# A change to a kernel

A Trainium2 kernel in raw Bass. Each change is traced through the code before it is run; then its result is given, and at the end why.

## The inputs

From the reference program:

~~~python
kernel_name = 'mk_xattn_ffn_d1_seqx_r8_18c863'
~~~

The reference program's inputs, by name, type and shape:

~~~text
x: float32 [8, 128, 512]
ctx_4096: float32 [8, 128, 512]
mask_1x1xSxS2_bk0: bool [1, 1, 128, 128]
L0_xattn_Wq: float32 [512, 4096]
L0_xattn_Wk: float32 [512, 1024]
L0_xattn_Wv: float32 [512, 1024]
L0_xattn_Wo: float32 [4096, 512]
L0_ffn_w1: float32 [1376, 512]
L0_ffn_w2: float32 [1376, 512]
L0_ffn_w3: float32 [512, 1376]
~~~

## The kernel

This version passes the check below. Parts that the changes do not touch are left out, as marked.

~~~python
import numpy as np
import concourse.bass as bass
import concourse.mybir as mybir
B, S, D = 8, 128, 512
TOK = B * S
KT = D // 128
NKV, G, DH = 8, 4, 128
NQ = NKV * G
HID = 1376
HT = -(-HID // 128)
HLAST = HID - 128 * (HT - 1)
BLK = 64
# ... lines 13 to 20 left out
def nf4_constants():
    code = np.array(NF4_CODE, np.float32)
    bounds = (code[:-1] + code[1:]) * np.float32(0.5)
    steps = []
    for i in range(15):
        d = np.float32(code[i + 1] - code[i])
        for c in (d, np.nextafter(d, np.float32(9)), np.nextafter(d, np.float32(-9))):
            if np.float32(code[i] + c) == code[i + 1]:
# ... lines 29 to 32 left out
def build(nc, x_d, ctx_t, wk_d, wv_d, wq_d, wo_d, nf_first, nf_rest, mask_t, table_d, out_d):
    from contextlib import ExitStack
# ... lines 35 to 37 left out
    ctx = ExitStack()
    with ctx:
        def sem(name):
            return ctx.enter_context(nc.semaphore(name))
        def sb(name, shape, dt=f32, where=ctx):
            return where.enter_context(nc.sbuf_tensor(name, shape, dt))
        y = sb("y", [128, B, D])
        tab = sb("tab", [128, 3, 128])
        mt8 = sb("mt8", [128, S], u8)
# ... lines 47 to 54 stand in the diff
        mv = sb("mv", [128, B, 2])
        veps = sb("veps", [128, B])
        half_neg = sb("half_neg", [128, B])
        guess = sb("guess", [128, B])
        corr = sb("corr", [128, B])
        rstd = sb("rstd", [128, B])
        nfv = sb("nfv", [128, CH])
# ... lines 62 to 69 left out
        with ExitStack() as start:
            early = sb("early", [128, 8, 512], f32, start)
        with ExitStack() as down:
# ... lines 73 to 75 left out
        with ExitStack() as ffn:
            hh = sb("hh", [128, HT, TOK], f32r, ffn)
            hl = sb("hl", [128, HT, TOK], f32r, ffn)
            with ExitStack() as down:
# ... lines 80 to 85 left out
        vcur = sb("vcur", [128, B, DH + 1])
        sw = sb("sw", [128, 2, 512])
        eb = sb("eb", [128, 2, 512])
        qT = sb("qT", [128, 2, G, 512])
        wqh = sb("wqh", [128, G, KT, 128], f32r)
        wql = sb("wql", [128, G, KT, 128], f32r)
        with ExitStack() as kv_phase:
# ... lines 93 to 95 left out
            wcl1 = sb("wcl1", [128, KT, 512], f32r, kv_phase)
        wch, wcl = [wch0, wch1], [wcl0, wcl1]
        woh0 = sb("woh0", [128, G, D], f32r)
        wol0 = sb("wol0", [128, G, D], f32r)
        ath = sb("ath", [128, 4, 512], f32r)
        atl = sb("atl", [128, 4, 512], f32r)
        vst = sb("vst", [128, 4, 512])
# ... lines 103 to 110 stand in the diff
        vs_d = nc.dram_tensor("vs_scratch", (NKV, 2, 128, B // 2, DH), f32, kind="Internal").ap()
        dq12 = nc.dram_tensor("dq12_scratch", (128, 2 * NFW), f32, kind="Internal").ap()
        dq3 = nc.dram_tensor("dq3_scratch", (128, NFW), f32, kind="Internal").ap()
        bank = [ctx.enter_context(nc.psum_tensor(f"bank{i}", [128, 512], f32)) for i in range(5)]
        avp = ctx.enter_context(nc.psum_tensor("avp", [128, 2, 512], f32))
        trp = ctx.enter_context(nc.psum_tensor("trp", [128, 512], f32))
        prj, prj2, lgp = [bank[0], bank[1]], [bank[2], bank[3]], bank[4]
        trg = [trp, lgp]
        tab_in, mask_in, x_in = sem("tab_in"), sem("mask_in"), sem("x_in")
        piece_in = [sem(f"piece_in{i}") for i in range(4)]
        early_in = [sem(f"early_in{i}") for i in range(8)]
        piece_hi, piece_lo, piece_lo_dve = sem("piece_hi"), sem("piece_lo"), sem("piece_lo_dve")
        k_out = [sem(f"k_out{i}") for i in range(8)]
        v_out = [sem(f"v_out{i}") for i in range(4)]
        k_in = [sem("k_in0"), sem("k_in1")]
        v_in = [sem("v_in0"), sem("v_in1")]
        nf_in, nf_step, nf_above, nf_out = sem("nf_in"), sem("nf_step"), sem("nf_above"), sem("nf_out")
# ... lines 128 to 135 stand in the diff
        av_done, recip_done, an_done = sem("av_done"), sem("recip_done"), sem("an_done")
        at_done, at_hi, at_lo = sem("at_done"), sem("at_hi"), sem("at_lo")
        out_done, y_done = sem("out_done"), sem("y_done")
        wt_done, wt_hi, wt_lo = sem("wt_done"), sem("wt_hi"), sem("wt_lo")
        gate_done, silu_done, h_done, h_hi, h_lo = (sem("gate_done"), sem("silu_done"), sem("h_done"), sem("h_hi"),
                                                    sem("h_lo"))
        mask_step = sem("mask_step")
        down_done, final_done, stored = sem("down_done"), sem("final_done"), sem("stored")
        block = ctx.enter_context(nc.Block())
        def wait(eng, what, value):
            if not isinstance(value, int) or value > 0:
                eng.wait_ge(what, value)
        NSTEP = NKV * B
        NUNIT = NKV * 2 * G
        AHEAD = 6
        def unit_parts(u):
            return u // 8, u % 8 // 4, u % 4
# ... lines 153 to 158 stand in the diff
                wait(eng, piece_lo_dve, n // 2)
            else:
                eng.wait_ge(piece_lo, n - WO0 // 2)
        def source(n):
            if 4 <= n < 12:
                return early[:, n - 4, :], early_in[n - 4], 16
            return stage[:, n % 4, :], piece_in[n % 4], 16 * (1 if n < 4 else n // 4 - 1)
# ... lines 166 to 174 left out
        UNITS = [(0, 0), (1, 0), (0, 1), (1, 1)] + [(t, half) for t in range(2, HT) for half in range(2)]
# ... lines 176 to 183 left out
        def first_query(v):
            return {8: 0, 10: 1, 12: 2, 13: 3, 14: 4, 15: 5}.get(v)
# ... lines 186 to 192 left out
        def wt_bank(n):
            return prj[n % 2] if n < 2 else trg[n % 2]
        def xt_bank(b):
            return prj[b % 2][:, :] if b < 4 else avp[:, b % 2, :]
        @block.sync
        def _(sp):
            def piece(n, src, slot):
                split(sp, n - 3)
                sp.dma_start(stage[:, slot, :], src).then_inc(piece_in[slot], 16)
            def first_piece(n):
                table, back = [(ctx_t, 0), (wk_d, 4), (ctx_t, 4), (wk_d, 8), (wv_d, 16), (wv_d, 16), (wq_d, WQ0)][n // 4]
                if n >= 12:
                    split(sp, n - 3 if n >= 16 else n - 11)
                dst, arrived, _ = source(n)
                sp.dma_start(dst, table[n - back]).then_inc(arrived, 16)
            def nf_load(src, c):
                wait(sp, nf_above, 15 * c)
                sp.dma_start(nfv[:, :], src).then_inc(nf_in, 16)
# ... lines 211 to 216 stand in the diff
                sp.dma_start(ks_d[4 * c + kvl, half], qT[:, u % 8 // 4, u % 4, :]).then_inc(k_out[u % 8], 16)
            for n in range(12):
                first_piece(n)
            sp.dma_start(mt8[:, :], mask_t).then_inc(mask_in, 16)
            sp.dma_start(tab[:, :, :], table_d).then_inc(tab_in, 16)
            for n in range(12, 16):
                first_piece(n)
            sp.dma_start(y[:, :, :], x_d.rearrange("b s d -> s b d")).then_inc(x_in, 16)
# ... lines 225 to 236 stand in the diff
                if v == 4:
                    nf_load(nf_first[:, CH:2 * CH], 1)
                if v == 5:
                    nf_store(dq3[:, 0:CH], 0)
                    for n in range(28, 32):
                        piece(n, wo_d[n - WO0], n % 4)
                if v == 8:
                    for i in range(8):
                        wait(sp, k_out[i], 32)
                    for i in range(4):
                        wait(sp, v_out[i], 16)
                    wait(sp, consts, 2)
                    sp.dma_start(kcur[:, 0, :], ks_d[0, 0]).then_inc(k_in[0], 16)
                    sp.dma_start(vcur[:, 0:4, 0:DH], vs_d[0, 0]).then_inc(v_in[0], 16)
                c, b = v // B, v % B
# ... lines 252 to 257 stand in the diff
                kv, i = p // 8, p % 8
                if kv < NKV - 1:
                    src = wq_d[(kv + 1) * 4 + i] if i < 4 else wo_d[(kv + 1) * 4 + i - 4]
# ... lines 261 to 286 stand in the diff
                        weights_in(n)
                nf_load(nf_first[:, 3 * CH:4 * CH] if last else nf_rest[:, kv * CH:(kv + 1) * CH], kv + 3)
            def weights_in(n):
                if n < 4:
                    split(sp, 8 * NKV + 24)
                wait(sp, wt_done, n - 3)
                col = (n % 2) * NFW + (n // 2) * D
                sp.dma_start(stage[:, n % 4, :], dq12[:, col:col + D]).then_inc(piece_in[n % 4], 16)
            sp.dma_start(kcur[:, 1, :], ks_d[0, 1]).then_inc(k_in[1], 16)
            sp.dma_start(vcur[:, 4:8, 0:DH], vs_d[0, 1]).then_inc(v_in[1], 16)
            for p in range(3):
                head_piece(p)
# ... lines 299 to 302 left out
            wait(sp, nf_out, 16 * 10)
# ... lines 304 to 310 left out
            wait(sp, nf_out, 16 * 12)
            w3v = dq3[:, 0:4 * HID].rearrange("p (i h) -> p i h", i=4)
            for n in range(HT):
                m = 2 * HT + n
                cols = 128 if n < HT - 1 else HLAST
                wait(sp, wt_done, m - 3)
                sp.dma_start(stage[:, m % 4, :].rearrange("p (i h) -> p i h", i=4)[:, :, 0:cols],
                             w3v[:, :, n * 128:n * 128 + cols]).then_inc(piece_in[m % 4], 16)
            for b in range(B):
                wait(sp, final_done, b + 1)
                sp.dma_start(out_d[b], y[:, b, :]).then_inc(stored, 16)
            wait(sp, stored, 16 * B)
        @block.tensor
        def _(pe):
# ... lines 325 to 330 left out
                return last
            def transpose4(out, src, p=128):
                for i in range(4):
                    last = nc.tensor.transpose(out[0:p, i * 128:(i + 1) * 128], src(i), tab[:, 2, :])
                return last
            def q_unit(u):
# ... lines 337 to 343 stand in the diff
                    nc.tensor.matmul(o, wqh[:, g, k, :], xl[:, k, cs], start=False, stop=False)
                    last = nc.tensor.matmul(o, wql[:, g, k, :], xh[:, k, cs], start=False, stop=k == KT - 1)
                last.then_inc(proj_done, 1)
            def out_unit(j):
                kv, b = j // B, j % B
                if b == 0:
                    split(pe, 8 * kv + 32)
                pe.wait_ge(at_lo, j + 1)
                wait(pe, y_done, j - 1)
                o, slot = prj2[j % 2][:, :], j % 4
                wh, wl = woh[kv % 2], wol[kv % 2]
                for g in range(G):
                    ah, al = ath[:, slot, g * 128:(g + 1) * 128], atl[:, slot, g * 128:(g + 1) * 128]
# ... lines 357 to 359 left out
                last.then_inc(out_done, 1)
            for u in range(NK):
                c, half, kvl = u // 8, u % 8 // 4, u % 4
                if u == 0:
                    split(pe, 8)
                if u == 4:
# ... lines 366 to 372 stand in the diff
                if u == 0:
                    pe.wait_ge(masks, 1)
                    pe.wait_ge(consts, 1)
                    nc.tensor.matmul(trp[:, 0:S], ones[:, :], maskf[:, :], start=True, stop=True)\
                        .then_inc(mask_count, 1)
                if 6 <= u < 14:
                    i = u - 6
                    pe.wait_ge(xn_done, i + 1)
                    wait(pe, xt_lo, i)
                    if i == 0:
                        pe.wait_ge(masks, 2)
                        pe.wait_ge(tab_in, 16)
                    transpose4(trp, lambda k: nrm[:, i % 2, k * 128:(k + 1) * 128]).then_inc(xt_done, 1)
            for v in range(16):
# ... lines 387 to 389 left out
                wait(pe, v_copied, v - 1)
# ... lines 391 to 393 left out
                u = first_query(v)
                if u is not None:
                    pe.wait_ge(xt_lo, 8)
                    q_unit(u)
            def logits(j):
                kv, h, s = j // B, j % B // 4, j % 4
                if s == 0:
                    pe.wait_ge(roped, NK + 8 * kv + 4 * h + 4)
                    pe.wait_ge(k_in[h], 16 * kv + 16)
                wait(pe, weights_done, j)
                nc.tensor.matmul(lgp[:, :], kcur[:, h, s * 128:(s + 1) * 128],
                                 qT[:, h, :, s * 128:(s + 1) * 128], start=True, stop=True).then_inc(logits_done, 1)
            def weighted_values(j):
# ... lines 407 to 410 left out
                wait(pe, an_done, j)
                for g in range(G):
                    av = nc.tensor.matmul(avp[:, g // 2, (g % 2) * (DH + 1):(g % 2 + 1) * (DH + 1)],
                                          eb[:, b % 2, g * 128:(g + 1) * 128], vcur[:, b, :],
                                          start=True, stop=True)
                av.then_inc(av_done, 1)
            def head(kv):
                last = kv == NKV - 1
                for b in range(B):
                    j = 8 * kv + b
                    weighted_values(j)
                    if j + AHEAD < NUNIT:
                        q_unit(j + AHEAD)
# ... lines 424 to 426 left out
                    wait(pe, at_lo, j)
                    transpose4(trp, lambda g: nrm[:, b % 2, g * 128:(g + 1) * 128]).then_inc(at_done, 1)
                    if j > 0:
                        out_unit(j - 1)
                    if last and b in (3, 4):
                        weight_transposes(b - 3)
                    if last and b in (5, 6):
                        token_transposes(2 * b - 10)
                        token_transposes(2 * b - 9)
# ... lines 436 to 442 stand in the diff
                    pe.wait_ge(weights_done, NKV * B)
                else:
                    pe.wait_ge(wt_lo, n - 1)
                transpose4(wt_bank(n), lambda k: stage[:, n % 4, k * 128:(k + 1) * 128]).then_inc(wt_done, 1)
            def token_transposes(b):
                pe.wait_ge(xn_done, B + b + 1)
# ... lines 449 to 454 left out
                transpose4(xt_bank(b), lambda k: sw[:, b % 2, k * 128:(k + 1) * 128]).then_inc(xt_done, 1)
# ... lines 456 to 459 left out
            def hidden(n, w):
                t, half = UNITS[n]
                cs = slice(half * 512, (half + 1) * 512)
                if w == 0:
                    pe.wait_ge(wt_lo, 2 * t + 2)
                    if n in (0, 2):
                        pe.wait_ge(xt_lo, B + 4 * (half + 1))
                    wait(pe, h_done, n - 1)
                return three((prj, prj2)[w][n % 2][:, :],
# ... lines 469 to 485 left out
            for n in range(2, len(UNITS)):
                t, half = UNITS[n]
                if n > 3 and half == 0 and t < HT - 1:
# ... lines 489 to 492 left out
            def w3_transposes(n):
# ... lines 494 to 496 left out
                wait(pe, wt_lo, m - 1)
# ... lines 498 to 504 left out
            outs = [prj[0], prj[1], prj2[0], prj2[1]]
# ... lines 506 to 518 left out
                pe.wait_ge(final_done, b - 3)
                for n in range(HT):
                    last = down(b, n, outs[b - 4][:, :])
                last.then_inc(down_done, 1)
        @block.scalar
        def _(act):
            def nf_above_bound(c, i):
# ... lines 526 to 536 stand in the diff
                if n < 36:
                    hi = woh0[:, slot, :] if n < 32 else flat(wqh[:, slot, :, :])
                    act.wait_ge(*((vproj_done, 8) if n < 32 else (proj_done, NK + 5 + slot)))
                else:
                    kv = (n - 32) // 8
                    if n % 8 < 4:
                        hi = flat(wqh[:, slot, :, :])
                        act.wait_ge(proj_done, NK + 8 * kv + 5 + slot)
                    else:
                        hi = woh[(kv + 1) % 2][:, slot, :]
                        act.wait_ge(*((out_done, 8 * kv) if kv > 0 else (vproj_done, 16)))
                nc.scalar.activation(hi, stage[:, slot, :], ACT.Copy).then_inc(piece_hi, 1)
# ... lines 549 to 555 stand in the diff
                    nc.scalar.activation(xh[:, :, i * 128:(i + 1) * 128],
                                         trp[:, :].rearrange("p (k t) -> p k t", k=KT), ACT.Copy).then_inc(xt_hi, 1)
                if u == 0:
                    act.wait_ge(consts, 3)
                for i in nf_keys(u):
                    nf_above_bound(0, i)
            for v in range(16):
                act.wait_ge(vproj_done, v + 1)
                wait(act, v_out[v % 4], 16 * (v // 4))
                nc.scalar.activation(vst[:, v % 4, :], prj2[v % 2][:, :], ACT.Copy).then_inc(v_copied, 1)
# ... lines 566 to 574 stand in the diff
                    high(28 + v - 9)
            def weights(j):
                act.wait_ge(logits_done, j + 1)
                nc.scalar.activation(lgp[:, :], lgp[:, :], ACT.Tanh, scale=MULT / CAP).then_inc(tanh_done, 1)
                act.wait_ge(tanh_done, j + 1)
                nc.scalar.activation(lgp[:, :], lgp[:, :], ACT.Exp, scale=CAP).then_inc(exp_done, 1)
            def head(kv):
                last = kv == NKV - 1
                for b in range(B):
                    j = 8 * kv + b
                    bounds = nf_head(b, last)
                    for i in bounds[0:1]:
# ... lines 587 to 594 stand in the diff
                    wait(act, out_done, j - 3)
                    nc.scalar.activation(ath[:, j % 4, :], trp[:, :], ACT.Copy).then_inc(at_hi, 1)
                    for i in bounds[1:]:
                        nf_above_bound(kv + 2, i)
                    if last and b == 5:
                        weight_hi(0)
                        weight_hi(1)
# ... lines 602 to 606 left out
            def weight_hi(n):
# ... lines 608 to 610 left out
                nc.scalar.activation(wgh[:, n // 2 % 2, n % 2, :, :],
                                     wt_bank(n)[:, :].rearrange("p (k h) -> p k h", k=KT), ACT.Copy).then_inc(wt_hi, 1)
            def token_hi(b):
                act.wait_ge(xt_done, B + b + 1)
                nc.scalar.activation(xh[:, :, b * 128:(b + 1) * 128],
                                     xt_bank(b).rearrange("p (k t) -> p k t", k=KT), ACT.Copy).then_inc(xt_hi, 1)
            def silu(n):
                act.wait_ge(gate_done, n + 1)
                wait(act, h_done, n - 1)
                nc.scalar.activation(sg[:, n % 2, :], prj[n % 2][:, :], ACT.Silu).then_inc(silu_done, 1)
# ... lines 621 to 628 left out
            for n in range(len(UNITS)):
                t, half = UNITS[n]
# ... lines 631 to 636 left out
                if n > 3 and half == 0 and t < HT - 1:
# ... lines 638 to 643 left out
            for n in range(HT):
                m = 2 * HT + n
                p = 128 if n < HT - 1 else HLAST
                act.wait_ge(wt_done, m + 1)
                if n == 0:
                    act.wait_ge(gate_done, 2 * HT)
                nc.scalar.activation(w3h[0:p, n, :].rearrange("h (a r q) -> h a q r", a=2, q=2),
                                     trg[m % 2][0:p, :].rearrange("h (a q r) -> h a q r", a=2, q=2), ACT.Copy)\
                    .then_inc(wt_hi, 1)
        @block.vector
# ... lines 654 to 661 stand in the diff
                return ap.rearrange("p (b o) -> p b o", o=1).to_broadcast([128, CH // BLK, BLK])
            def nf(c, i):
                if i == 0:
                    dve.wait_ge(nf_in, 16 * c + 16)
                if i > 0 or not isinstance(c, int) or c > 0:
                    dve.wait_ge(nf_step, NF_STEPS * c + i)
                if i == 0:
                    op = nc.vector.tensor_reduce(nfm[:, :], blocks(nfv[:, :]), axis=AX.X, op=ALU.max,
                                                 apply_absolute_value=True)
                elif i == 1:
                    op = nc.vector.scalar_tensor_tensor(nfg[:, :], nfm[:, :], 0.0, nfm[:, :], ALU.is_equal, ALU.add)
                elif i == 2:
                    op = nc.vector.reciprocal(nfr[:, :], nfg[:, :])
                elif i == 3:
                    op = nc.vector.tensor_tensor(blocks(nfv[:, :]), blocks(nfv[:, :]), spread(nfr[:, :]), ALU.mult)
                else:
                    b = i - 4
                    dve.wait_ge(nf_above, 15 * c + b + 1)
                    if b == 0:
                        if not isinstance(c, int) or c > 0:
                            dve.wait_ge(nf_out, 16 * c)
                        op = nc.vector.tensor_scalar(nfa[:, :], nfp[:, 0, :], STEPS[0], NF4_CODE[0], ALU.mult, ALU.add)
                    else:
# ... lines 685 to 695 stand in the diff
                last = nc.vector.memset(bnd[:, i:i + 1], -BOUNDS[i])
            last.then_inc(consts, 1)
            nc.vector.memset(half_neg[:, :], -0.5).then_inc(consts, 1)
            def first_piece(n):
                src, arrived, value = source(n)
                hi, lo = parts(n)
                if n == 16:
                    dve.wait_ge(proj_done, 8)
                if n == 20:
                    dve.wait_ge(proj_done, 16)
                dve.wait_ge(arrived, value)
                nc.vector.tensor_copy(hi, src).then_inc(piece_hi, 1)
                if n % 2:
                    dve.wait_ge(piece_hi, n + 1)
                    nc.vector.tensor_tensor(lo, src, as_f32(hi), ALU.subtract).then_inc(piece_lo_dve, 1)
            for n in range(12):
                first_piece(n)
            dve.wait_ge(mask_in, 16)
            nc.vector.tensor_copy(maskf[:, :], mt8[:, :]).then_inc(masks, 1)
            dve.wait_ge(mask_count, 1)
            dve.wait_ge(tab_in, 16)
            nc.vector.tensor_scalar(nomask[:, :], trp[:, 0:S], 0.5, None, ALU.is_lt).then_inc(mask_step, 1)
# ... lines 718 to 725 stand in the diff
                last.then_inc(ln_step, 1)
                dve.wait_ge(ln_step, 6 * k + 1)
                for b in tokens:
                    last = nc.vector.bn_aggr(mv[:, b, :], stat[:, b, :])
                last.then_inc(ln_step, 1)
                dve.wait_ge(ln_step, 6 * k + 2)
                bs = slice(tokens[0], tokens[-1] + 1)
                nc.vector.tensor_scalar(veps[:, bs], mv[:, bs, 1], EPS, None, ALU.add).then_inc(ln_var, 1)
            def ln_rstd(k, tokens):
                bs = slice(tokens[0], tokens[-1] + 1)
                dve.wait_ge(ln_guess, k + 1)
                nc.vector.tensor_tensor(corr[:, bs], guess[:, bs], guess[:, bs], ALU.mult).then_inc(ln_step, 1)
                dve.wait_ge(ln_step, 6 * k + 3)
                nc.vector.tensor_tensor(corr[:, bs], corr[:, bs], veps[:, bs], ALU.mult).then_inc(ln_step, 1)
                dve.wait_ge(ln_step, 6 * k + 4)
                nc.vector.tensor_scalar(corr[:, bs], corr[:, bs], -0.5, 1.5, ALU.mult, ALU.add).then_inc(ln_step, 1)
                dve.wait_ge(ln_step, 6 * k + 5)
                nc.vector.tensor_tensor(rstd[:, bs], guess[:, bs], corr[:, bs], ALU.mult).then_inc(ln_step, 1)
# ... lines 744 to 746 left out
                ln_rstd(k, tokens)
            def normalise(b, to):
                nc.vector.tensor_scalar(to[:, b % 2, :], y[:, b, :], mv[:, b, 0:1], rstd[:, b:b + 1],
                                        ALU.subtract, ALU.mult).then_inc(xn_done, 1)
            def token_lo(b, round, src):
                dve.wait_ge(xt_hi, 8 * round + b + 1)
                ts = slice(b * 128, (b + 1) * 128)
# ... lines 754 to 762 stand in the diff
                if u == 1:
                    dve.wait_ge(x_in, 16)
                    for b in range(4):
                        nc.vector.bn_stats(stat[:, b, :], y[:, b, :])
                if u == 2:
                    ln_moments(0, range(B), 4)
                if u == 3:
# ... lines 770 to 778 left out
                if 8 <= u < 12:
                    first_piece(u + 8)
# ... lines 781 to 785 left out
            for n in range(20, 24):
                first_piece(n)
            for v in range(16):
                if v < 4:
                    first_piece(24 + v)
                if v == 6:
                    for i in range(3):
                        nf(1, i)
                chunk, bounds = nf_values(v)
                for i in bounds[0:1]:
# ... lines 796 to 804 stand in the diff
                dve.wait_ge(exp_done, j + 1)
                wait(dve, av_done, j - 1)
                nc.vector.tensor_tensor(eb[:, j % 2, :].rearrange("p (g t) -> p g t", g=G),
                                        lgp[:, :].rearrange("p (g t) -> p g t", g=G),
                                        maskf[:, :].rearrange("p (o t) -> p o t", o=1).to_broadcast([128, G, S]),
                                        ALU.mult).then_inc(weights_done, 1)
            def add_out(unit):
                dve.wait_ge(out_done, unit + 1)
                nc.vector.tensor_tensor(y[:, unit % 8, :], prj2[unit % 2][:, :], y[:, unit % 8, :], ALU.add)\
                    .then_inc(y_done, 1)
            def head(kv):
                last = kv == NKV - 1
                for b in range(B):
# ... lines 818 to 820 left out
                    dve.wait_ge(av_done, j + 1)
                    nc.vector.reciprocal(rs[:, :].rearrange("p (a c) -> p a c", a=2),
                                         avp[:, :, DH:2 * (DH + 1):DH + 1]).then_inc(recip_done, 1)
                    dve.wait_ge(recip_done, j + 1)
                    nc.vector.tensor_tensor(
                        nrm[:, b % 2, :].rearrange("p (a c d) -> p a c d", a=2, c=2),
                        avp[:, :, 0:2 * (DH + 1)].rearrange("p a (c d) -> p a c d", c=2)[:, :, :, 0:DH],
                        rs[:, :].rearrange("p (a c o) -> p a c o", a=2, c=2).to_broadcast([128, 2, 2, DH]),
                        ALU.mult).then_inc(an_done, 1)
                    bounds = nf_head(b, last)
                    before = max(1, len(bounds) - 1)
                    for i in bounds[:before]:
                        nf(kv + 2, 4 + i)
                    if b == 0:
                        for i in range(3):
# ... lines 836 to 845 stand in the diff
                    nc.vector.tensor_tensor(atl[:, j % 4, :], trp[:, :], as_f32(ath[:, j % 4, :]),
                                            ALU.subtract).then_inc(at_lo, 1)
                    if j + 2 < NSTEP:
# ... lines 849 to 854 stand in the diff
                    if last and b == 5:
                        weight_lo(0)
                        weight_lo(1)
                        dve.wait_ge(y_done, NSTEP - 4)
                        ln_moments(2, range(2, 4))
                        for i in range(2):
                            token_lo(i, 1, xt_bank(i))
                        ln_rstd(2, range(2, 4))
                        normalise(2, sw)
                        normalise(3, sw)
# ... lines 865 to 879 left out
            normalise(4, sw)
            normalise(5, sw)
# ... lines 882 to 886 left out
            for b in range(4, 6):
                token_lo(b, 1, xt_bank(b))
                normalise(b + 2, sw)
            def hidden(n):
                t, half = UNITS[n]
                dve.wait_ge(silu_done, n + 1)
                wait(dve, h_lo, n - 1)
                nc.vector.tensor_tensor(hf[:, n % 2, :], prj2[n % 2][:, :], sg[:, n % 2, :], ALU.mult)\
                    .then_inc(h_done, 1)
                dve.wait_ge(h_done, n + 1)
                nc.vector.tensor_copy(hh[:, t, half * 512:(half + 1) * 512], hf[:, n % 2, :]).then_inc(h_hi, 1)
            for n in range(len(UNITS)):
                t, half = UNITS[n]
# ... lines 900 to 905 left out
                if n > 3 and half == 0 and t < HT - 1:
# ... lines 907 to 923 left out
            outs = [prj[0], prj[1], prj2[0], prj2[1]]
            for b in range(B):
                dve.wait_ge(down_done, b + 1)
                nc.vector.tensor_tensor(y[:, b, :], outs[b % 4][:, :], y[:, b, :], ALU.add).then_inc(final_done, 1)
        @block.gpsimd
        def _(pool):
            def low(slot, hi, lo, n):
                pool.wait_ge(piece_hi, n + 1)
# ... lines 932 to 945 stand in the diff
                nc.gpsimd.tensor_tensor(lo, source(n)[0], hi.bitcast(f32), ALU.subtract).then_inc(piece_lo, 1)
            def power(k, tokens):
                pool.wait_ge(ln_var, k + 1)
                bs = slice(tokens[0], tokens[-1] + 1)
                nc.gpsimd.tensor_tensor(guess[:, bs], veps[:, bs], half_neg[:, bs], ALU.pow).then_inc(ln_guess, 1)
            def nf_scale(c, i, what, by):
                pool.wait_ge(nf_step, NF_STEPS * c + i)
                blocks = what[:, :].rearrange("p (b e) -> p b e", e=BLK)
                nc.gpsimd.tensor_tensor(blocks, blocks, by[:, :].rearrange("p (b o) -> p b o", o=1)
# ... lines 955 to 963 stand in the diff
                    power(0, range(B))
                if u in (8, 10):
                    first_low(u + 8)
            for n in range(20, 28, 2):
                first_low(n)
            nf_scale(0, 19, nfa, nfm)
# ... lines 970 to 977 stand in the diff
                    for n in (28 + u - 1, 29 + u - 1):
                        low(n % 4, woh0[:, n % 4, :], wol0[:, n % 4, :], n)
            def head(kv):
                last = kv == NKV - 1
                for b in range(B):
                    j, slot = 8 * kv + b, b % 4
# ... lines 984 to 986 left out
                    if not last and b < 4:
                        low(slot, flat(wqh[:, slot, :, :]), flat(wql[:, slot, :, :]), 32 + j)
                    elif not last:
                        low(slot, woh[(kv + 1) % 2][:, slot, :], wol[(kv + 1) % 2][:, slot, :], 32 + j)
                    if j + AHEAD < NUNIT:
                        query_rope(j + AHEAD)
# ... lines 993 to 1001 left out
            for n, (t, half) in enumerate(UNITS):
                cs = slice(half * 512, (half + 1) * 512)
# ... lines 1004 to 1010 left out
def kernel(x, ctx_4096, mask_1x1xSxS2_bk0, L0_xattn_Wq, L0_xattn_Wk, L0_xattn_Wv, L0_xattn_Wo,
# ... lines 1012 to 1014 left out
    f = np.ascontiguousarray
    x, ctx_ = np.asarray(x), np.asarray(ctx_4096)
    ct = ctx_.reshape(TOK, D).T.reshape(KT, 128, 2, 512).transpose(2, 0, 1, 3).reshape(8, 128, 512)
    wk = np.asarray(L0_xattn_Wk).reshape(KT, 128, 2, 512).transpose(2, 0, 1, 3).reshape(8, 128, 512)
    wv = np.asarray(L0_xattn_Wv).reshape(KT, 128, 2, 512).transpose(2, 0, 1, 3).reshape(8, 128, 512)
    wq = np.asarray(L0_xattn_Wq).reshape(KT, 128, NQ, 128).transpose(2, 1, 0, 3).reshape(NQ, 128, 512)
    wo = np.asarray(L0_xattn_Wo).reshape(NQ, 128, D)
    w1, w2, w3 = (np.asarray(w) for w in (L0_ffn_w1, L0_ffn_w2, L0_ffn_w3))
    parts = [np.pad(w, ((0, HT * 128 - HID), (0, 0))).reshape(HT, 128, D).transpose(1, 0, 2).reshape(128, NFW)
             for w in (w1, w2)]
    parts.append(np.pad(w3.reshape(2, 128, 2 * HID).transpose(1, 0, 2).reshape(128, 4 * HID),
                        ((0, 0), (0, NFW - 4 * HID))))
    nf = np.split(np.concatenate(parts, axis=1), 12, axis=1)
    nf_first, nf_rest = (np.concatenate([nf[c] for c in cs], axis=1) for cs in ([8, 9, 0, 10, 11], range(1, 8)))
# ... lines 1029 to 1035 stand in the diff
              "wo_pieces": f(wo), "nf_first": f(nf_first), "nf_rest": f(nf_rest), "mask_t": mask, "tables": table}
    args = [nc.dram_tensor(name, a.shape, mybir.dt.from_np(a.dtype), kind="ExternalInput").ap()
            for name, a in arrays.items()]
    out = nc.dram_tensor("out", (B, S, D), mybir.dt.float32, kind="ExternalOutput").ap()
    build(nc, *args, out)
    r = run_bass_kernel_spmd(nc, [arrays], core_ids=[0])
    return r.results[0]["out"]
~~~

## The check

Each version is built for the chip and then run in the instruction-level simulator with its race detector on. The run must end, and the outputs must be finite and agree with the reference within bounds. A version can fail by a data race, a semaphore race, a deadlock, NaN or inf, wrong values, a read of memory that it has not written, or a refusal by the build. The simulator fills memory that was never written with NaN and refuses most reads of bytes that still belong to an earlier tile.

## Change 1, to the kernel above

~~~diff
--- before.py
+++ after.py
@@ -47,8 +47,7 @@
         maskf = sb("maskf", [128, S])
         nomask = sb("nomask", [128, S])
         keep = sb("keep", [128, S])
-        cosq = sb("cosq", [128, S])
-        sinq = sb("sinq", [128, S])
+        csq = sb("csq", [128, 2, S])
         ones = sb("ones", [128, 128])
         stat = sb("stat", [128, B, 6])
         bnd = sb("bnd", [128, 15])
@@ -103,8 +102,12 @@
         with ExitStack() as context:
             cth = sb("cth", [128, KT, TOK], f32r, context)
             ctl = sb("ctl", [128, KT, TOK], f32r, context)
+        with ExitStack() as loop:
+            cs_loop = sb("cs_loop", [128, 2, 2, 512], f32, loop)
         sb("ffn_place", [128, 6144])
         woh1 = sb("woh1", [128, G, D], f32r)
+        with ExitStack() as start:
+            cs_start = sb("cs_start", [128, 2, 2, 512], f32, start)
         wol1 = sb("wol1", [128, G, D], f32r)
         woh, wol = [woh0, woh1], [wol0, wol1]
         ks_d = nc.dram_tensor("ks_scratch", (NKV, 2, 128, 512), f32, kind="Internal").ap()
@@ -128,8 +131,8 @@
         consts, masks, mask_count = sem("consts"), sem("masks"), sem("mask_count")
         ln_var, ln_guess, ln_step = sem("ln_var"), sem("ln_guess"), sem("ln_step")
         xn_done, xt_done, xt_hi, xt_lo = sem("xn_done"), sem("xt_done"), sem("xt_hi"), sem("xt_lo")
-        proj_done, swapped, cos_done, sin_done, roped = (sem("proj_done"), sem("swapped"), sem("cos_done"),
-                                                         sem("sin_done"), sem("roped"))
+        proj_done, cs_done, roped = sem("proj_done"), sem("cs_done"), sem("roped")
+        swapped = [sem("swapped0"), sem("swapped1")]
         vproj_done, v_copied = sem("vproj_done"), sem("v_copied")
         logits_done, tanh_done, exp_done, weights_done = (sem("logits_done"), sem("tanh_done"), sem("exp_done"),
                                                           sem("weights_done"))
@@ -153,6 +156,8 @@
         NK = 16
         WQ0, WO0 = 24, 28
         NF_STEPS = 20
+        def products(ru, slot):
+            return (cs_start if ru < NK + AHEAD else cs_loop)[:, slot, :, :]
         def split(eng, n):
             if isinstance(n, int) and n <= WO0:
                 wait(eng, piece_lo, (n + 1) // 2)
@@ -211,6 +216,15 @@
             def nf_store(dst, c):
                 wait(sp, nf_step, NF_STEPS * c + NF_STEPS)
                 sp.dma_start(dst, nfa[:, :]).then_inc(nf_out, 16)
+            def swap(ru, slot):
+                sp.wait_ge(cs_done, ru + 1)
+                wait(sp, roped, ru - 1)
+                part = products(ru, slot)
+                sp.dma_start(sw[0:64, slot, :], part[64:128, 1, :]).then_inc(swapped[slot], 16)
+                sp.dma_start(sw[64:128, slot, :], part[0:64, 1, :]).then_inc(swapped[slot], 16)
+            def query_swap(u):
+                if u < NUNIT:
+                    swap(NK + u, u % 2)
             def k_store(u):
                 wait(sp, roped, u + 1)
                 c, half, kvl = u // 8, u % 8 // 4, u % 4
@@ -225,12 +239,14 @@
             nf_load(nf_first[:, 0:CH], 0)
             for n in range(16, 20):
                 first_piece(n)
-            for u in range(8):
-                k_store(u)
-            for n in range(20, 24):
-                first_piece(n)
-            for u in range(8, 16):
-                k_store(u)
+            for u in range(NK):
+                swap(u, u % 2)
+                if u > 0:
+                    k_store(u - 1)
+                if u == 8:
+                    for n in range(20, 24):
+                        first_piece(n)
+            k_store(NK - 1)
             for n in range(24, 28):
                 first_piece(n)
             for v in range(16):
@@ -252,6 +268,9 @@
                 wait(sp, v_copied, v + 1)
                 sp.dma_start(vs_d[4 * c:4 * c + 4, b // 4, :, b % 4, :].rearrange("k t d -> t k d"),
                              vst[:, v % 4, :].rearrange("t (k d) -> t k d", k=4)).then_inc(v_out[v % 4], 16)
+                u = first_query(v)
+                if u is not None:
+                    query_swap(u)
             for i in range(4):
                 wait(sp, v_out[i], 64)
             def head_piece(p):
@@ -261,26 +280,36 @@
                     piece(32 + p, src, p % 4)
             def head(kv):
                 last = kv == NKV - 1
-                head_piece(8 * kv + 3)
+                j = 8 * kv
+                head_piece(j + 3)
                 if kv > 0:
-                    wait(sp, av_done, 8 * kv)
+                    wait(sp, av_done, j)
                     sp.dma_start(vcur[:, 4:8, 0:DH], vs_d[kv, 1]).then_inc(v_in[1], 16)
                 nf_store(dq3[:, CH:2 * CH] if kv == 0 else dq12[:, (kv - 1) * CH:kv * CH], kv + 1)
-                head_piece(8 * kv + 4)
+                query_swap(j + AHEAD)
+                head_piece(j + 4)
+                query_swap(j + AHEAD + 1)
                 if not last:
-                    wait(sp, logits_done, 8 * kv + 4)
+                    wait(sp, logits_done, j + 4)
                     sp.dma_start(kcur[:, 0, :], ks_d[kv + 1, 0]).then_inc(k_in[0], 16)
-                head_piece(8 * kv + 5)
-                head_piece(8 * kv + 6)
+                head_piece(j + 5)
+                query_swap(j + AHEAD + 2)
+                head_piece(j + 6)
+                query_swap(j + AHEAD + 3)
+                head_piece(j + 7)
                 if not last:
-                    wait(sp, av_done, 8 * kv + 4)
+                    wait(sp, av_done, j + 4)
                     sp.dma_start(vcur[:, 0:4, 0:DH], vs_d[kv + 1, 0]).then_inc(v_in[0], 16)
-                head_piece(8 * kv + 7)
+                query_swap(j + AHEAD + 4)
+                head_piece(j + 8)
+                query_swap(j + AHEAD + 5)
                 if not last:
-                    wait(sp, logits_done, 8 * kv + 8)
+                    wait(sp, logits_done, j + 8)
                     sp.dma_start(kcur[:, 1, :], ks_d[kv + 1, 1]).then_inc(k_in[1], 16)
-                for p in range(8 * kv + 8, 8 * kv + 11):
-                    head_piece(p)
+                head_piece(j + 9)
+                query_swap(j + AHEAD + 6)
+                head_piece(j + 10)
+                query_swap(j + AHEAD + 7)
                 if last:
                     wait(sp, nf_out, 16 * 7)
                     for n in range(4):
@@ -337,7 +366,7 @@
                 kv, half, g = unit_parts(u)
                 if half == 0:
                     split(pe, WQ0 + g + 1 if kv == 0 else 8 * kv + 25 + g)
-                wait(pe, cos_done, NK + u - 1)
+                wait(pe, cs_done, NK + u - 1)
                 o, cs = prj[u % 2][:, :], slice(half * 512, (half + 1) * 512)
                 for k in range(KT):
                     nc.tensor.matmul(o, wqh[:, g, k, :], xh[:, k, cs], start=k == 0, stop=False)
@@ -366,7 +395,7 @@
                     split(pe, 12)
                 if u == 8:
                     split(pe, 16)
-                wait(pe, cos_done, u - 1)
+                wait(pe, cs_done, u - 1)
                 cs = slice(half * 512, (half + 1) * 512)
                 three(prj[u % 2][:, :], [(wch[c][:, k, kvl * 128:(kvl + 1) * 128], wcl[c][:, k, kvl * 128:(kvl + 1) * 128],
                                           cth[:, k, cs], ctl[:, k, cs]) for k in range(KT)]).then_inc(proj_done, 1)
@@ -436,7 +465,7 @@
             def weight_transposes(n):
                 pe.wait_ge(piece_in[n % 4], 16 * (STAGED + n // 4 + 1))
                 if n < 2:
-                    pe.wait_ge(cos_done, NK + NUNIT)
+                    pe.wait_ge(cs_done, NK + NUNIT)
                 elif n == 2:
                     pe.wait_ge(at_lo, NKV * B)
                 elif n == 3:
@@ -526,11 +555,6 @@
                 wait(act, nf_step, NF_STEPS * c + (4 if i < 2 else 3 + i))
                 nc.scalar.activation(nfp[:, i % 2, :], nfv[:, :], ACT.Sign, bias=bnd[:, i:i + 1])\
                     .then_inc(nf_above, 1)
-            def swap(ru, slot):
-                act.wait_ge(proj_done, ru + 1)
-                wait(act, roped, ru - 1)
-                nc.scalar.activation(sw[0:64, slot, :], prj[slot][64:128, :], ACT.Copy)
-                nc.scalar.activation(sw[64:128, slot, :], prj[slot][0:64, :], ACT.Copy).then_inc(swapped, 1)
             def high(n):
                 slot = n % 4
                 act.wait_ge(piece_in[slot], 16 * (n // 4 - 1))
@@ -549,7 +573,6 @@
             def flat(ap):
                 return ap.rearrange("p k n -> p (k n)")
             for u in range(NK):
-                swap(u, u % 2)
                 if 6 <= u < 14:
                     i = u - 6
                     act.wait_ge(xt_done, i + 1)
@@ -566,9 +589,6 @@
                 chunk, bounds = nf_values(v)
                 for i in bounds[0:1]:
                     nf_above_bound(chunk, i)
-                u = first_query(v)
-                if u is not None:
-                    swap(NK + u, u % 2)
                 for i in bounds[1:]:
                     nf_above_bound(chunk, i)
                 if 9 <= v < 13:
@@ -587,8 +607,6 @@
                         nf_above_bound(kv + 2, i)
                     if not last:
                         high(32 + j)
-                    if j + AHEAD < NUNIT:
-                        swap(NK + j + AHEAD, (j + AHEAD) % 2)
                     if j + 2 < NSTEP:
                         weights(j + 2)
                     act.wait_ge(at_done, j + 1)
@@ -654,8 +672,6 @@
         def _(dve):
             def as_f32(ap):
                 return ap.bitcast(f32)
-            def batches(table):
-                return table.rearrange("p (o t) -> p o t", o=1).to_broadcast([128, 4, S])
             def blocks(ap):
                 return ap.rearrange("p (b e) -> p b e", e=BLK)
             def spread(ap):
@@ -685,11 +701,14 @@
                         op = nc.vector.scalar_tensor_tensor(nfa[:, :], nfp[:, b % 2, :], STEPS[b], nfa[:, :],
                                                             ALU.mult, ALU.add)
                 op.then_inc(nf_step, 1)
-            def cos_part(ru, slot, dst, cos):
-                dve.wait_ge(swapped, ru + 1)
-                nc.vector.tensor_tensor(dst.rearrange("p (b t) -> p b t", b=4),
-                                        prj[slot][:, :].rearrange("p (b t) -> p b t", b=4), batches(cos), ALU.mult)\
-                    .then_inc(cos_done, 1)
+            def rope_parts(ru, slot, both):
+                dve.wait_ge(proj_done, ru + 1)
+                wait(dve, roped, ru - 1)
+                nc.vector.tensor_tensor(
+                    products(ru, slot).rearrange("p c (b t) -> p c b t", b=4),
+                    prj[slot][:, :].rearrange("p (o b t) -> p o b t", o=1, b=4).to_broadcast([128, 2, 4, S]),
+                    both.rearrange("p c (o t) -> p c o t", o=1).to_broadcast([128, 2, 4, S]), ALU.mult)\
+                    .then_inc(cs_done, 1)
             nc.vector.memset(ones[:, :], 1.0).then_inc(consts, 1)
             nc.vector.memset(vcur[:, :, :], 1.0).then_inc(consts, 1)
             for i in range(15):
@@ -718,8 +737,8 @@
             nc.vector.tensor_scalar(keep[:, :], trp[:, 0:S], 0.5, None, ALU.is_gt).then_inc(mask_step, 1)
             dve.wait_ge(mask_step, 2)
             nc.vector.tensor_tensor(maskf[:, :], maskf[:, :], nomask[:, :], ALU.add)
-            nc.vector.tensor_tensor(cosq[:, :], tab[:, 0, :], keep[:, :], ALU.mult)
-            nc.vector.tensor_tensor(sinq[:, :], tab[:, 1, :], keep[:, :], ALU.mult).then_inc(masks, 1)
+            nc.vector.tensor_tensor(csq[:, 0, :], tab[:, 0, :], keep[:, :], ALU.mult)
+            nc.vector.tensor_tensor(csq[:, 1, :], tab[:, 1, :], keep[:, :], ALU.mult).then_inc(masks, 1)
             def ln_moments(k, tokens, ahead=0):
                 for b in tokens[ahead:]:
                     last = nc.vector.bn_stats(stat[:, b, :], y[:, b, :])
@@ -754,9 +773,7 @@
                 nc.vector.tensor_tensor(xl[:, :, ts], src.rearrange("p (k t) -> p k t", k=KT),
                                         as_f32(xh[:, :, ts]), ALU.subtract).then_inc(xt_lo, 1)
             for u in range(NK):
-                if u >= 8:
-                    dve.wait_ge(k_out[u - 8], 16)
-                cos_part(u, u % 2, qT[:, u % 8 // 4, u % 4, :], tab[:, 0, :])
+                rope_parts(u, u % 2, tab[:, 0:2, :])
                 if u < 2:
                     first_piece(12 + 2 * u)
                     first_piece(13 + 2 * u)
@@ -796,9 +813,7 @@
                     nf(chunk, 4 + i)
                 u = first_query(v)
                 if u is not None:
-                    _, half, g = unit_parts(u)
-                    dve.wait_ge(k_out[4 * half + g], 32)
-                    cos_part(NK + u, u % 2, qT[:, half, g, :], cosq[:, :])
+                    rope_parts(NK + u, u % 2, csq[:, :, :])
                 for i in bounds[1:]:
                     nf(chunk, 4 + i)
             def mask(j):
@@ -836,10 +851,7 @@
                             nf(kv + 2, i)
                     u = j + AHEAD
                     if u < NUNIT:
-                        _, half, g = unit_parts(u)
-                        if u < 8:
-                            dve.wait_ge(k_out[u], 32)
-                        cos_part(NK + u, u % 2, qT[:, half, g, :], cosq[:, :])
+                        rope_parts(NK + u, u % 2, csq[:, :, :])
                     for i in bounds[before:]:
                         nf(kv + 2, 4 + i)
                     dve.wait_ge(at_hi, j + 1)
@@ -849,6 +861,7 @@
                         mask(j + 2)
                     if last and b == 4:
                         dve.wait_ge(y_done, NSTEP - 5)
+                        dve.wait_ge(roped, NK + NUNIT)
                         ln_stats(1, range(0, 2))
                         normalise(0, sw)
                         normalise(1, sw)
@@ -932,14 +945,10 @@
                 nc.gpsimd.tensor_tensor(lo, stage[:, slot, :], hi.bitcast(f32), ALU.subtract).then_inc(piece_lo, 1)
             def flat(ap):
                 return ap.rearrange("p k n -> p (k n)")
-            def rope(ru, slot, dst, sin):
-                pool.wait_ge(swapped, ru + 1)
-                part = sw[:, slot, :].rearrange("p (b t) -> p b t", b=4)
-                nc.gpsimd.tensor_tensor(part, part, sin.rearrange("p (o t) -> p o t", o=1).to_broadcast([128, 4, S]),
-                                        ALU.mult).then_inc(sin_done, 1)
-                pool.wait_ge(cos_done, ru + 1)
-                pool.wait_ge(sin_done, ru + 1)
-                nc.gpsimd.tensor_tensor(dst, dst, sw[:, slot, :], ALU.add).then_inc(roped, 1)
+            def rope(ru, slot, dst):
+                pool.wait_ge(cs_done, ru + 1)
+                pool.wait_ge(swapped[slot], 32 * (ru // 2 + 1))
+                nc.gpsimd.tensor_tensor(dst, products(ru, slot)[:, 0, :], sw[:, slot, :], ALU.add).then_inc(roped, 1)
             def first_low(n):
                 pool.wait_ge(piece_hi, n + 1)
                 hi, lo = parts(n)
@@ -955,9 +964,10 @@
                                         .to_broadcast([128, CH // BLK, BLK]), ALU.mult).then_inc(nf_step, 1)
             for n in range(0, 12, 2):
                 first_low(n)
-            pool.wait_ge(tab_in, 16)
             for u in range(NK):
-                rope(u, u % 2, qT[:, u % 8 // 4, u % 4, :], tab[:, 1, :])
+                if u >= 8:
+                    pool.wait_ge(k_out[u - 8], 16)
+                rope(u, u % 2, qT[:, u % 8 // 4, u % 4, :])
                 if u < 2:
                     first_low(12 + 2 * u)
                 if u == 2:
@@ -970,8 +980,12 @@
             nf_scale(1, 3, nfv, nfr)
             pool.wait_ge(masks, 2)
             def query_rope(u):
-                _, half, g = unit_parts(u)
-                rope(NK + u, u % 2, qT[:, half, g, :], sinq[:, :])
+                kv, half, g = unit_parts(u)
+                if u < 8:
+                    pool.wait_ge(k_out[u], 32)
+                else:
+                    pool.wait_ge(logits_done, 8 * (kv - 1) + 4 * half + 4)
+                rope(NK + u, u % 2, qT[:, half, g, :])
             for u in range(AHEAD):
                 query_rope(u)
                 if u in (1, 3):
@@ -1029,7 +1043,7 @@
     mask = f(np.asarray(mask_1x1xSxS2_bk0)[0, 0].T)
     inv = (np.float32(1.0) / np.float32(10000.0) ** (np.arange(0, DH, 2, dtype=np.float32) / np.float32(DH))).astype(np.float32)
     phase = np.tile(np.arange(S, dtype=np.float32)[None, :] * inv[:, None], (2, 1)).astype(np.float32)
-    sign = np.where(np.arange(DH) < DH // 2, -1.0, 1.0)[:, None]
+    sign = np.where(np.arange(DH) < DH // 2, 1.0, -1.0)[:, None]
     table = np.stack([np.cos(phase), sign * np.sin(phase), np.eye(128)], axis=1).astype(np.float32)
     nc = bacc.Bacc("TRN2", target_bir_lowering=False, num_devices=1)
     arrays = {"x_in": f(x), "ctx_pieces": f(ct), "wk_pieces": f(wk), "wv_pieces": f(wv), "wq_pieces": f(wq),
~~~

### Trace

1. The diff, in order.
- `cosq` and `sinq` become `csq` [128,2,S].
- `cs_loop` and `cs_start`, each [128,2,2,512] f32, are added in scoped stacks near `ffn_place`, `woh1` and `wol1`.
- Semaphores `cos_done` and `sin_done` go; `cs_done` and the pair `swapped[0..1]` come. `products(ru, slot)` picks the buffer.
- Sync queue: `swap` and `query_swap` are added as DMAs into `sw`. The K loop, V loop and `head` are re-interleaved with them.
- Tensor queue: the waits on `cos_done` become waits on `cs_done`.
- Scalar queue: `swap` and its calls are removed.
- Vector queue: `cos_part` becomes `rope_parts`, which writes both products from `prj`. A wait for `roped` at NK+NUNIT is added.
- Pool queue: `rope` becomes one add. The `tab_in` wait goes; `k_out` and `logits_done` waits come.
- Host: the sign of the sine table is flipped.

2. Space. `cth` and `ctl` take 16 KiB each, 32 KiB in all. `ffn_place` (24 KiB) plus `woh1` (8 KiB) cover the same 32 KiB. `cs_loop` (8 KiB) lies on the start of `cth`, and `cs_start` (8 KiB) lies exactly on `wol1`. `csq` is as large as the two tensors it replaces. There is no growth.

3. Does `cs_loop` clobber `cth`? It serves ru >= NK+AHEAD = 22, i.e. query unit 6 onward. `rope_parts(22)` waits `proj_done` >= 23, and that matmul is issued after all 16 V projections. The Trainium skill's tensor engine page states that matmuls complete in program order, so the reads of `cth` are over. Closed.

4. Does `wol1` clobber `cs_start`? The first write to `wol1` is the pool's `low` for n = 36 at j = 4. It follows pool `rope(21)`, which waited for its swap. The DMA reads and vector writes for ru < 22 are therefore finished. Closed for those DMA reads and vector writes.

5. Values. The swap moves `part[64:128, 1]` to `sw[0:64]`, so the sine factor is now applied before the move. Rows 64..127 must carry -sin for the lower half to get -x2·sin, and `np.where(... < DH // 2, 1.0, -1.0)` gives that. `phase` repeats in both halves. The query mask `keep` varies only along the free dimension in what `csq` shows, so the exchange of halves keeps it. The signs agree.

6. Operands. `rope_parts` reads one PSUM tensor (`prj`) and one SBUF tensor, and writes fp32 to SBUF. The pool add has only SBUF operands. Each swap issues two DMAs of +16, so 32 per swap and slot. Units 0, 2, 4 give `swapped[0]` 32, 64, 96, matching `32 * (ru // 2 + 1)`. Can two swaps on one slot be in flight together? `wait(sp, roped, ru - 1)` before swap ru means rope ru-2 is done, and that rope had waited the full count. Closed.

7. Progress at the start, since the swap now sits on the sync queue. Its printed order is: `first_piece` 0..11, mask, tables, `first_piece` 12..15, x, `nf_load` 0, `first_piece` 16..19, and only then `swap(0, 0)`. For n = 12..15 the wait is `split(sp, n - 11)`, that is split 1..4, needing `piece_lo` at most 2. These pass.

8. For n = 16, `split(sp, n - 3 if n >= 16 ...)` is `split(sp, 13)`. As 13 <= WO0 = 28, it waits `piece_lo` >= (13+1)//2 = 7 and `piece_lo_dve` >= 13//2 = 6. Who supplies them?
The vector side increments `piece_lo_dve` for odd n = 1, 3, 5, 7, 9, 11, which is 6. That half is met.
The other half counts pool instructions: `for n in range(0, 12, 2): first_low(n)` handles n = 0, 2, 4, 6, 8, 10, so `piece_lo` reaches 6.

9. Where is the seventh? The pool then enters `for u in range(NK)`, and at u = 0 the order is `rope(u, u % 2, qT[...])` followed by `if u < 2: first_low(12 + 2 * u)`. The seventh increment is `first_low(12)`, behind `rope(0)`.

10. What does `rope(0)` need? `pool.wait_ge(cs_done, 1)` is supplied by the vector engine: `proj_done` 1 comes from the first K projection, which needs only `split(pe, 8)`. Then `pool.wait_ge(swapped[slot], 32 * (ru // 2 + 1))` asks `swapped[0]` >= 32. Only `swap` on the sync queue increments `swapped`, and its first call follows the loop `for n in range(16, 20): first_piece(n)`.

11. The cycle is therefore: sync at piece 16 waits for `piece_lo` = 7; the pool must issue `first_low(12)` for that; the pool stands in `rope(0)` waiting for `swapped[0]` = 32; the sync queue must get past piece 16 to issue it.
Is there another source for `piece_lo`? The printed increments are in `low` and `first_low`, both on the pool queue. Could the vector split of piece 12 help? It increments only `piece_hi`, and piece 13 increments `piece_lo_dve`. Neither raises `piece_lo`. Before the change the scalar engine supplied `swapped` straight after `proj_done`, independently of the sync queue, so the pool could pass.

12. Can the others release it? `rope_parts(1)` needs `proj_done` 2 and no `roped`. `rope_parts(2)` waits `roped` >= 1, which never comes. The tensor engine reaches unit 2, then unit 3 waits `cs_done` >= 2, and unit 4 needs `split(pe, 12)`. None leads to a swap.

13. Remaining places, briefly. In `head(0)`, `query_swap(6)` stands before `head_piece(4)`, whose wait is for `low(32)`, issued before `query_rope(6)`; that order is sound. `query_rope(12)` needs `logits_done` 8, and logits 7 does not need rope 12. `qT` reuse for units >= 8 is covered by the `logits_done` value for the same half. The later interleaving shows no second cycle in the printed lines.

14. Weighing. The circle in steps 8 to 11 depends on fixed queue orders and exact counts, so it holds on every schedule, in the first K unit. No race or wrong value found above precedes it. The forecast is a run that stops with the sync and pool queues waiting on each other.

Verdict before the run: it deadlocks (chance of passing: 2 in 100).

### Result

The version deadlocked.

~~~text
DeadlockException: Deadlock detected!
simulate(): machine quiescent with 66 timeline(s) still parked — deadlock:
  core 0 I-5126: parked on SemWait { wait: SyncWait { sync_type: semaphore, id: 145, ant_name: Some("xt_done"), wait_mode: sem_ge_imm, wait_value: Some(1), wait_reg: None }, receive_overhead_ns: 8 }
  core 0 I-6423: parked on SemWait { wait: SyncWait { sync_type: semaphore, id: 150, ant_name: Some("roped"), wait_mode: sem_ge_imm, wait_value: Some(1), wait_reg: None }, receive_overhead_ns: 7 }
[cut]
~~~

## Trying a fix

Steps 8 to 11 found it: no swap is issued, so `roped` stays below the printed 1; the list is cut. Piece 18 likewise needs `first_low(14)`, so both splits must precede `rope(0)`. Pieces 22 and 23 repeat the cycle and must follow `swap(10, 0)`.

~~~diff
--- before.py
+++ after.py
@@ -244,5 +244,5 @@
                 if u > 0:
                     k_store(u - 1)
-                if u == 8:
+                if u == 10:
                     for n in range(20, 24):
                         first_piece(n)
@@ -963,5 +963,5 @@
                 nc.gpsimd.tensor_tensor(blocks, blocks, by[:, :].rearrange("p (b o) -> p b o", o=1)
                                         .to_broadcast([128, CH // BLK, BLK]), ALU.mult).then_inc(nf_step, 1)
-            for n in range(0, 12, 2):
+            for n in range(0, 16, 2):
                 first_low(n)
             for u in range(NK):
@@ -969,6 +969,4 @@
                     pool.wait_ge(k_out[u - 8], 16)
                 rope(u, u % 2, qT[:, u % 8 // 4, u % 4, :])
-                if u < 2:
-                    first_low(12 + 2 * u)
                 if u == 2:
                     power(0, range(B))
~~~

`first_low(14)` needs only `rope_parts(1)`, which waits for no rope, so `piece_lo` reaches 8 and pieces 16 to 19 go out. At u = 10, swaps 9 and 10 are issued, which lets both `first_low(18)` and `first_piece(19)` run. Counts and space stay unchanged, and nothing in the K loop uses pieces 20 to 23. The remaining risk is a race over the overlaid buffers, or an order in left-out lines. Chance of passing: 82 in 100.

The patched version passed the check.

The run ends with correct outputs, which confirms the three hunks together; none was tested alone, and the patched version was not run on a chip. The patch cures both circular waits. "must precede `rope(0)`" is too strong: issuing `swap(0, 0)` and `swap(1, 1)` before piece 16 would also serve. "needs only `rope_parts(1)`" is too: it waits for `piece_hi` >= 15. Given up: on the pool queue `rope(0)` now stands behind `first_low(12)` and `first_low(14)`, and on the sync queue pieces 20 and 21 now stand behind swaps 9 and 10.

## Why change 1 failed

The deciding rule comes from the code: an in-order queue must not wait for a count that its own later instruction enables, directly or through another queue. Before the change the scalar queue made the swaps, so the wait before piece 16 on the sync queue could not hold back `rope(0)`. The second fault follows the same rule: a load on the sync queue must stand behind every swap whose rope precedes, on the pool queue, a split that the load's wait counts.

A chip would hang too, since the Trainium skill's page on debugging hangs names unsatisfiable semaphore waits as a cause.

The trace in hindsight. Steps 8 to 11 decided it, and their recount holds.

Step 13 is false in "The later interleaving shows no second cycle in the printed lines." At u == 8, piece 22 calls `split(sp, 19)`, needing `piece_lo` >= 10, while pool can have only 9 (six, then 12, 14, 16) until `rope(10)`, whose swap comes later on the sync queue. The patched version does not have this cycle. No run showed it by itself, since the failing version stopped earlier.

Step 13 also leans on partly left-out lines for the order of logits in `head`. The passing run reached the overlaid buffers and the flipped sign, and it agrees with steps 3 to 6.

To carry over. When work moves onto an in-order queue, count every wait ahead of each moved instruction and check that none needs a count enabled by that instruction. After finding one cycle, recount the later waits too: here pieces 22 and 23 hid another.
